# A change to a kernel

A Trainium2 kernel in raw Bass. Each change is traced through the code before it is run; then its result is given, and at the end why.

## The inputs

From the reference program:

~~~python
kernel_name = 'mk_cond_seq_d2_seqx_r4_374a93'
~~~

The reference program's inputs, by name, type and shape:

~~~text
x: float32 [16, 256, 256]
cond_1024: float32 [16, 256]
mask_BxS_bf0: bool [16, 256]
L0_cond_Wqkv: float32 [256, 768]
L0_cond_Wproj: float32 [256, 256]
L0_cond_bproj: float32 [256]
L0_cond_W1: float32 [256, 1024]
L0_cond_b1: float32 [1024]
L0_cond_W2: float32 [1024, 256]
L0_cond_b2: float32 [256]
L0_cond_g1: float32 [256]
L0_cond_be1: float32 [256]
L0_cond_g2: float32 [256]
L0_cond_be2: float32 [256]
L0_cond_Wada: float32 [256, 1536]
L0_cond_bada: float32 [1536]
L1_cond_w_adaln1: float32 [512, 256]
L1_cond_b_adaln1: float32 [512]
L1_cond_w_adaln2: float32 [512, 256]
L1_cond_b_adaln2: float32 [512]
L1_cond_wq: float32 [256, 256]
L1_cond_bq: float32 [256]
L1_cond_wk: float32 [256, 256]
L1_cond_bk: float32 [256]
L1_cond_wv: float32 [256, 256]
L1_cond_bv: float32 [256]
L1_cond_wo: float32 [256, 256]
L1_cond_bo: float32 [256]
L1_cond_w1: float32 [1024, 256]
L1_cond_b1: float32 [1024]
L1_cond_w2: float32 [256, 1024]
L1_cond_b2: float32 [256]
~~~

## The kernel

This version passes the check below. Parts that the changes do not touch are left out, as marked.

~~~python
import concourse.bass as bass
from concourse import mybir
from contextlib import ExitStack
LAYERS, B, T, D = 2, 16, 256, 256
H, HD = 16, 16
F = 4 * D
P = 128
NF, NM, NT = D // P, F // P, T // P
EPS = 1e-5
SCALE = HD ** -0.5
BIG = -1e30
LOWEST = -3.0e38
GROUP = 4
NG = H // GROUP
SLOTS = H // 2
# ... lines 16 to 25 stand in the diff
COLS, _at = {}, 0
for _name, _n in [("g1", NF), ("be1", NF), ("g2", NF), ("be2", NF), ("b1_0", NM),
                  ("bada", 6 * NF), ("bada1", 4 * NF), ("bqk", 2 * NF), ("bv", NF), ("b1_1", NM)]:
    COLS[_name] = (_at, _n)
# ... lines 30 to 33 left out
ROWS_IN = ["bproj", "b2_0", "bo", "b2_1", "gate_attn", "gate_mlp"]
class Step:
    def __init__(self, const):
        self.const = const
    def __sub__(self, k):
        return Step(self.const - k)
    def within(self, n):
        return 0 <= self.const < n
    def mod(self, m):
        return self.const % m
    def half(self):
        return Step(self.const // 2)
    def count(self, each, plus=0):
        v = self.const * each + plus
        return v if v > 0 else None
# ... lines 49 to 62 left out
def build(nc, x_in, cond_in, mask_in, wa_in, w1_in, w2_in, ada0_in, ada1_in, cols_in, rows_in, ident_in,
# ... lines 64 to 66 left out
    with ExitStack() as ctx:
        def sb(name, shape, dt=fp32):
            return ctx.enter_context(nc.sbuf_tensor(name, shape, dt))
        def bank(name):
            return ctx.enter_context(nc.psum_tensor(name, [P, 512], fp32))
        def sem(name):
            return ctx.enter_context(nc.semaphore(name))
        x_sb = sb("x_sb", [P, B * NT * D])
# ... lines 75 to 83 left out
        q_stack = sb("q_stack", [P, SBUFS, 2 * SLOTS, T], f32r)
        k_stack = sb("k_stack", [P, SBUFS, SLOTS, T], f32r)
        v_sb = sb("v_sb", [P, VBUFS, NT, H, 32])
        probs = sb("probs", [P, 8, 512])
        stats = sb("stats", [P, 2, NT, 6])
        mv = sb("mv", [P, 2, NT, 2])
        rstd = sb("rstd", [P, 2, NT])
        xn = sb("xn", [P, 2, NT, D])
# ... lines 92 to 94 left out
        q_split, k_split = qk_split[:, 0], qk_split[:, 1]
        maxima = sb("maxima", [P, 2, NT, H])
        negmax = sb("negmax", [P, 2, NT, 2, H], f32r)
        negmaxT = sb("negmaxT", [P, NT, 32])
        o_sb = sb("o_sb", [P, 2, NG, T])
        rsum = sb("rsum", [P, 2, H])
        packed = sb("packed", [P, NF, D])
        attnT = sb("attnT", [P, 2, NF, T], f32r)
        y_sb = sb("y_sb", [P, NT, D])
# ... lines 104 to 109 left out
        turned = o_flat[:, 0:H * T // 4].rearrange("p (f k n) -> p f k n", f=NF, n=32)
        attnT_full = o_flat[:, H * T // 4:][:, 0:NF * T].rearrange("p (f n) -> p f n", f=NF)
# ... lines 112 to 119 left out
        cond, silu, sig, mod0, mod1 = (in_probs(n * B).rearrange("p (j b) -> p j b", b=B)
# ... lines 121 to 125 left out
        ada0 = probs_flat[:, 0:NF * 6 * D].rearrange("p (f n) -> p f n", f=NF)
        ada1 = v_flat[:, v_flat.shape[1] // 2:][:, 0:NF * 4 * D].rearrange("p (f n) -> p f n", f=NF)
        wa_raw = [w[:, 0:NF * 4 * D].rearrange("p (f n) -> p f n", f=NF) for w in (o_flat, v_flat)]
        wo_raw = y_sb[:]
# ... lines 130 to 137 left out
        y_m = probs[:, 4:6].rearrange("p b (i n) -> p b i n", i=NT)
# ... lines 139 to 141 left out
        mv_m = sb("mv_m", [P, CT, 2])
        rstd_m = sb("rstd_m", [P, CT])
        half_power = sb("half_power", [P, CT])
        wm_dram = [nc.dram_tensor(f"w{i}_dram", shape, fp32, kind="Internal").ap()
# ... lines 146 to 155 stand in the diff
        late_loaded = sem("late_loaded")
        x_loaded = [sem(f"x_loaded{i}") for i in range(7)]
        wa_loaded = sem("wa_loaded")
        wa_high, wa_split = sem("wa_high"), sem("wa_split")
# ... lines 160 to 165 left out
        stack_set = [sem(f"stack_set{i}") for i in range(SBUFS)]
        vones_set = sem("vones_set")
        chain = sem("chain")
        expneg = sem("expneg")
        silu_ready = sem("silu_ready")
        mods_ready = sem("mods_ready")
        bv_spread = sem("bv_spread")
        setup_done = sem("setup_done")
# ... lines 174 to 185 left out
        xT_ready = sem("xT_ready")
        xm_high = sem("xm_high")
        xmT_ready = sem("xmT_ready")
        q_ready = sem("q_ready")
        k_ready = sem("k_ready")
        v_ready = sem("v_ready")
        q_hi = sem("q_hi")
        k_hi = sem("k_hi")
        q_lo = sem("q_lo")
        k_lo = sem("k_lo")
        v_copied = sem("v_copied")
        q_stacked = sem("q_stacked")
        k_stacked = sem("k_stacked")
# ... lines 199 to 215 left out
        y_copied = sem("y_copied")
# ... lines 217 to 235 left out
        NCH = B * T // CH
        AHEAD = 2
# ... lines 238 to 241 left out
        GATE_AT = ROWS_IN.index("gate_attn") * D
        VEC_LOADS, LATE_LOADS, STACK_LOADS = 3, 8, 6
        MAX_LOADS = P // 32
# ... lines 245 to 251 stand in the diff
        def xrows(b, tiles, first=0):
            at = b.count(NT * D, first * D)
            return x_sb[:, bass.ds(0 if at is None else at, tiles * D)]
        def in_layer(layer, b):
            return b - (-B * layer)
        def stack_of(g):
            return g.const % B % SBUFS
        def v_due(layer, t, only):
            if layer == 0 and t.const == AHEAD:
                return only is None
            return active(layer, t, only)[1].within(B)
        def active(layer, t, only):
# ... lines 264 to 267 left out
            if only == "project":
                return off, a, off, off, off
            if t.const == AHEAD:
# ... lines 271 to 273 left out
        def _(sp):
            def row(name):
                at = ROWS_IN.index(name)
                return rows_in[at:at + 1, :]
            xt = x_in.rearrange("(t p) d -> p t d", p=P)
            def load_x(i):
                at = slice(X_PARTS[i] * NT, X_PARTS[i + 1] * NT)
                sp.dma_start(x_sb[:].rearrange("p (t d) -> p t d", d=D)[:, at], xt[:, at, :])\
# ... lines 282 to 285 left out
            for dst, src in [(ada0[:, :, 0:EARLY], ada0_in[:, :, 0:EARLY]), (ident[:], ident_in)]:
                sp.dma_start(dst, src).then_inc(vec_loaded, 16)
            sp.dma_start(wa_raw[0], wa_in[0]).then_inc(wa_loaded, 16)
            load_x(1)
            for dst, src in [(ada0[:, :, EARLY:], ada0_in[:, :, EARLY:]),
# ... lines 291 to 294 left out
                sp.dma_start(dst, src).then_inc(late_loaded, 16)
            def stage_mlp_weights(layer, which, half):
                dst, src = wm_dram[which][layer], (w1_in, w2_in)[which][layer]
                n = dst.shape[1] // 2
                at = slice(half * n, (half + 1) * n)
                sp.dma_start(dst[:, at], src[:, at]).then_inc(wm_staged, 16)
            def load_mlp_weights(layer):
                sp.wait_ge(wm_staged, 16 * 8)
                for dst, src in ((w1_raw, wm_dram[0]), (w2_raw, wm_dram[1])):
                    sp.dma_start(dst, src[layer]).then_inc(wm_loaded, 16)
# ... lines 305 to 321 left out
            def load_gates(b, kind):
                at = b.count(1)
# ... lines 324 to 326 left out
            def when(sem, value):
                wait_apart(sp, sem, value, sp_passed)
            def restack(into, split, g, parts, done):
                for half in (0, 1):
                    for row, e in enumerate(parts):
                        p = HALF * half + HD * row
                        first = SLOTS * half if into is q_stack else 0
# ... lines 334 to 337 left out
            def step(layer, t, only=None):
                n, a, b, c, d = active(layer, t, only)
                if c.within(B):
                    g = in_layer(layer, c)
                    when(negmax_turned, g.count(1, 1))
                    rows = q_stack[ROW_MAX:ROW_MAX + 2, stack_of(g)].bitcast(fp32)\
                        .rearrange("e s (i b n) -> e s i b n", i=NT, n=32)
                    for blk in range(P // 32):
                        sp.dma_start(rows[:, :, :, blk], negmaxT[32 * blk:32 * (blk + 1)])\
                            .then_inc(max_loaded[g.mod(2)], 16)
                if a.within(B):
                    g = in_layer(layer, a)
                    par = g.mod(2)
                    if layer == 1 and a.const < SBUFS:
                        sp.wait_ge(st_ready, H * B)
                    else:
                        when(st_ready, g.count(H, H - SBUFS * H))
                    if layer == 1 and a.const == 1:
                        sp.wait_ge(m_h, NM * NCH)
                        constant_rows(1)
                    when(q_lo, g.count(1, 1))
                    restack(q_stack, q_split, g, (0, 1, 0), q_stacked)
                    if layer == 1 and a.const == 1:
                        sp.wait_ge(m_y, 2 * NCH - 1)
                        ones_rows(1)
                    if layer == 1 or a.const > 1:
                        when(k_lo, g.count(1, 1))
                        restack(k_stack, k_split, g, (0, 0, 1), k_stacked)
                    if layer == 1:
                        at = a.count(1)
                        row = mask_dram[bass.ds(0 if at is None else at, 1), :].unsqueeze(1)\
                            .to_broadcast((1, SLOTS, T))
                        sp.dma_start(k_stack[ROW_MASK:ROW_MASK + 1, stack_of(g)].bitcast(fp32), row)\
                            .then_inc(mask_loaded[par], 16)
                if layer == 0 and c.within(B):
                    if c.const == 0:
                        store_tables()
                    when(x_added, c.count(1, -1))
                    load_gates(c, 0)
            step(0, Step(1), "project")
            step(0, Step(2), "project")
            for layer in range(LAYERS):
                for t in steps(B, AHEAD, 5):
                    if layer == 0 and t.const == 2:
                        load_x(2)
                    step(layer, t)
# ... lines 384 to 390 left out
                if layer == 0:
                    sp.wait_ge(y_biased, B)
                    sp.dma_start(bias_rows[:, 0], row("b2_0").to_broadcast((P, D))).then_inc(bias_loaded, 16)
                    sp.wait_ge(st_ready, H * B)
                    for first in (0, SLOTS):
                        sp.dma_start(q_stack[ROW_MASK:ROW_MASK + 1, 0, first:first + SLOTS].bitcast(fp32),
                                     k_stack[ROW_MAX:ROW_MAX + 1, 0].bitcast(fp32)).then_inc(stack_set[0], 16)
                    sp.wait_ge(stack_set[0], 2 + 32)
                    for c in steps(NCH, 0, 1):
                        for i in range(2):
# ... lines 401 to 403 left out
                            else:
                                when(m_added, b.count(1, -1))
# ... lines 406 to 411 left out
                    step(1, Step(1), "project")
                    step(1, Step(2), "project")
# ... lines 414 to 418 left out
            for i in range(NCH):
                when(m_added, i * 2 + (2 * NCH + 2))
# ... lines 421 to 425 left out
        def _(pe):
            mm, transpose = nc.tensor.matmul, nc.tensor.transpose
            pe.wait_ge(vec_loaded, 16 * VEC_LOADS)
            pe.wait_ge(silu_ready, 1)
            def columns(bank, at, weights, first, rows):
                for f in range(NF):
                    last = mm(bank[:, at * B:(at + 1) * B], weights[:, f, first:first + P], rows[:, f],
# ... lines 433 to 439 stand in the diff
                    pe.wait_ge(late_loaded, 16 * LATE_LOADS)
                if s < 2 * NF:
                    last = columns(o_bank, s, ada0, COLUMN_PARTS[2] * D + s * P, silu)
                elif s < 6 * NF:
                    last = columns(o_bank, s, ada1, (s - 2 * NF) * P, cond)
                elif s < 6 * NF + len(GATE_PARTS):
                    n = s - 6 * NF
                    part = GATE_PARTS[n]
                    for f in range(NF):
                        last = mm(st_bank[0][0:B, n * D:(n + 1) * D], silu[:, f], ada0[:, f, part * D:(part + 1) * D],
                                  start=(f == 0), stop=(f == NF - 1))
                elif s == 6 * NF + len(GATE_PARTS):
                    pe.wait_ge(bv_spread, 1)
                    for f in range(NF):
                        last = mm(st_bank[1][:, 0:D], bv_wide[:, f], wo_raw[:, f], start=(f == 0), stop=(f == NF - 1))
                if s in (6 * NF - 1, 6 * NF + len(GATE_PARTS)):
                    last.then_inc(mods_ready, 1)
            TERMS = [(0, 0), (1, 0), (0, 1)]
            def product(dst, weights, rows, f, tiles):
                for n, (i, j) in enumerate(TERMS):
# ... lines 460 to 480 stand in the diff
                parity, blk = head_place(h)
                q = q_stack[0:ROW_MAX, stack_of(g), SLOTS * parity + blk]
                k = k_stack[0:ROW_MAX, stack_of(g), blk]
                if h == 0:
                    buf = stack_of(g)
                    if layer == 0 and g.const < SBUFS:
                        pe.wait_ge(stack_set[buf], 2)
                    if layer == 1 and g.const - B < SBUFS:
                        pe.wait_ge(stack_set[buf], 2 + 16 * (2 if buf == 0 else 4))
                    pe.wait_ge(q_stacked, g.count(16 * STACK_LOADS, 16 * STACK_LOADS))
                    pe.wait_ge(k_stacked, g.count(16 * STACK_LOADS, 16 * STACK_LOADS))
                    if layer == 1:
# ... lines 493 to 499 stand in the diff
                    mm(bank[:, P:3 * P], q[:, P:T], k, start=True, stop=False)
                    last = mm(bank[:, 0:P], q[:, 0:P], k[:, 0:P], start=False, stop=True)
                else:
                    for i in range(NT):
                        last = mm(bank[:, i * T:(i + 1) * T], q[:, i * P:(i + 1) * P], k, start=True, stop=True)
                last.then_inc(s_ready, 1)
            def scoresT(layer, g, h):
# ... lines 507 to 509 left out
                if h == 0:
                    pe.wait_ge(max_loaded[g.mod(2)], g.half().count(MAX_LOADS * 16, MAX_LOADS * 16))
                    if g.const == 0:
                        pe.wait_ge(setup_done, 3)
                wait(pe, exp_done, g.count(H, h - 1))
                bank = st_bank[h % 2]
                if layer == 0:
                    mm(bank[:, 0:T], k[:, 0:P], q, start=True, stop=False)
                    mm(bank[:, 2 * P:3 * P], k[:, P:T], q[:, P:T], start=False, stop=False)
                    last = mm(diagonal(bank), tri16[:], ident16[:].unsqueeze(1).to_broadcast((P, 2, P)),
                              start=False, stop=True)
                else:
                    for i in range(NT):
                        last = mm(bank[:, i * T:(i + 1) * T], k[:, i * P:(i + 1) * P], q, start=True, stop=True)
                last.then_inc(st_ready, 1)
            def attend(layer, g, r):
                pe.wait_ge(exp_done, g.count(H, GROUP * (r + 1)))
                if r == 0:
                    pe.wait_ge(v_copied, g.count(1, 1))
# ... lines 529 to 531 left out
                at = r % 2 * T
                first = P if layer == 0 else 0
                for kt in range(NT):
                    for j in range(GROUP):
                        h = GROUP * r + j
                        lo = first if kt else 0
                        last = mm(o_bank[32 * j:32 * j + 32, at + lo:at + T], v_sb[:, g.mod(VBUFS), kt, h, :],
                                  probs[:, h % 8, kt * T:kt * T + T - lo], start=(kt == 0), stop=(kt == NT - 1),
                                  tile_position=(0, 32 * j), skip_group_check=True)
                last.then_inc(pv_done, 1)
            def step(layer, t, only=None):
                n, a, b, c, d = active(layer, t, only)
                gn, ga, gb, gc, gd = (in_layer(layer, s) for s in (n, a, b, c, d))
                for s in range(H):
                    if b.within(B):
                        scores(layer, gb, s)
                    if s < LAG and d.within(B):
                        scoresT(layer, gd, s + H - LAG)
                    if s >= LAG and c.within(B):
                        scoresT(layer, gc, s - LAG)
                    if s == SLOT["xT"] and n.within(B):
                        pe.wait_ge(xn_ready, gn.count(1, 1))
                        bank = take(layer, t, "xT")
                        for f in range(NF):
                            for i in range(NT):
                                last = transpose(bank[:, f * T + i * P:f * T + (i + 1) * P],
                                                 xn[:, gn.mod(2), i, f * P:(f + 1) * P], ident[:])
                        last.then_inc(xT_ready, 1)
                    for name, first, ready in (("q", 0, q_ready), ("k", D, k_ready)):
                        if s in SLOT[name] and a.within(B):
                            m = SLOT[name].index(s)
                            if m == 0:
                                bank = take(layer, t, name)
# ... lines 565 to 571 stand in the diff
                        i = SLOT["v"].index(s)
# ... lines 573 to 579 stand in the diff
                                           [wa[:, e, f, 2 * D:3 * D] for e in range(2)], f, NF)
                        if i == NT - 1:
                            last.then_inc(v_ready, 1)
                    if s in SLOT["proj"] and d.within(B):
                        i = SLOT["proj"].index(s)
# ... lines 585 to 591 stand in the diff
                                           [wa[:, e, f, 3 * D:4 * D] for e in range(2)], f, NF)
                        if i == NT - 1:
                            last.then_inc(proj_ready, 1)
                    if s in PV_SLOT:
                        r = PV_SLOT.index(s)
                        g, on = (gc, c) if LAG + 5 + GROUP * r < H else (gd, d)
# ... lines 598 to 603 left out
                    if layer == 0 and t.const == AHEAD and only is None:
                        set_up(s)
            def project(bank, g, first, m):
                at = first + m * P
                for f in range(NF):
                    last = product(bank[:, m * T:(m + 1) * T], [wa[:, e, f, at:at + P] for e in range(2)],
                                   [xmT[:, g.mod(2), e, f, :] for e in range(2)], f, NF)
                return last
            def chunk_transposes(layer, a):
                ga = a - (-NCH * layer)
                pe.wait_ge(m_xn, ga.count(1, 1))
                for f in range(NF):
                    if a.const == 0:
                        pe.wait_ge(max_done, H * B * (layer + 1))
                    if a.const == 1:
                        pe.wait_ge(m_gelu, NM * NCH * layer + 6 + f)
                    wait(pe, m_xhigh, ga.count(2, f - 1))
                    for i in range(CT):
                        last = transpose(s_bank[f][:, i * P:(i + 1) * P], xn_m[:, i, f * P:(f + 1) * P], ident[:])
                    last.then_inc(m_xT, 1)
            def hidden(layer, b, m):
                gb = b - (-NCH * layer)
                first = b.const == 0
                if m == 0:
                    pe.wait_ge(m_xmT, gb.count(2, 2))
                if first:
                    pe.wait_ge(w1_split, NM * layer + m + 1)
                if first and m in (3, 4):
                    pe.wait_ge(exp_done, H * B * (layer + 1) - (4 - m))
                elif first:
# ... lines 634 to 636 left out
                bank = h_bank(b, m)
                for f in range(NF):
                    last = product(bank[:, :], [w1[:, e, f, m * P:(m + 1) * P] for e in range(2)],
                                   [xmT_m[:, e, f, :] for e in range(2)], f, NF)
                last.then_inc(m_h, 1)
            def mlp_step(layer, t):
                a, b = t, t - 1
                gb = b - (-NCH * layer)
                first = b.const == 0
                ahead = layer == 0 and t.const == MLP_END
                sooner = layer == 0 and t.const == MLP_END - 1
                if not first:
# ... lines 649 to 652 left out
                if ahead:
                    step(1, Step(1), "project")
                    step(1, Step(1), "new")
                for i in range(2):
                    wait(pe, m_ycopied, gb.count(2, i - 1))
                    for k in range(NT):
                        for m in range(NM):
                            if i == 0 and k == 0:
                                pe.wait_ge(m_hT, gb.count(NM, m + 1))
                                if first:
# ... lines 663 to 667 left out
                    if sooner and i == 0:
                        step(1, Step(0), "new")
                    if ahead and i == 0:
                        step(1, Step(2), "project")
            step(0, Step(0), "new")
            pe.wait_ge(setup_done, 1)
            step(0, Step(1), "project")
            step(0, Step(1), "new")
            step(0, Step(2), "project")
            for layer in range(LAYERS):
                for t in steps(B, AHEAD, 5):
                    step(layer, t)
# ... lines 680 to 682 left out
        def _(act):
# ... lines 684 to 686 left out
            act.wait_ge(setup_done, 1)
            cq = COLS["bqk"][0]
            def step(layer, t, only=None):
                n, a, b, c, d = active(layer, t, only)
                gn, ga, gc, gd = (in_layer(layer, s) for s in (n, a, c, d))
                def exponentials(g, h):
                    if g.const == 0 and h == 0:
                        act.wait_ge(setup_done, 3)
                    act.wait_ge(st_ready, g.count(H, h + 1))
                    wait(act, pv_done, g.count(NG, h // GROUP - 1))
                    n = 3 * P if layer == 0 else 4 * P
                    activation(probs[:, h % 8, 0:n], st_bank[h % 2][:, 0:n], ACT.Exp, scale=SCALE)\
                        .then_inc(exp_done, 1)
                def high(ready, done, stacked, bank, split, first):
                    act.wait_ge(ready, ga.count(1, 1))
                    wait(act, stacked, ga.count(16 * STACK_LOADS))
                    if layer == 0:
                        activation(split[:, 0], bank[:].rearrange("p (f n) -> p f n", f=NF), ACT.Copy)\
                            .then_inc(done, 1)
                    else:
                        for f in range(NF):
                            last = activation(split[:, 0, f], bank[:, f * T:(f + 1) * T], ACT.Identity,
                                              bias=cols[:, cq + first + f:cq + first + f + 1])
                        last.then_inc(done, 1)
                for s in range(H):
                    if s < LAG and d.within(B):
                        exponentials(gd, s + H - LAG)
# ... lines 714 to 722 stand in the diff
                            for row, e in enumerate((0, 0, 1)):
                                p = HALF * half + HD * row
                                act.dma_start(k_stack[p:p + HD, stack_of(ga)].bitcast(fp32)
                                              .rearrange("d (i f) n -> d i (f n)", f=NF),
                                              k_split[64 * half:64 * half + 64, e].bitcast(fp32)
                                              .rearrange("p f n -> p (f n)")).then_inc(k_stacked, 16)
                    if s == SLOT["v"][1] and v_due(layer, t, only):
                        ga = in_layer(layer, t - 1)
                        act.wait_ge(v_ready, ga.count(1, 1))
                        wait(act, pv_done, ga.count(NG, NG - VBUFS * NG))
# ... lines 733 to 739 stand in the diff
                        wait(act, proj_ready, gd.count(1))
                        if gd.const == 0:
                            act.wait_ge(mask_stored, 16)
                        activation(attnT[:, 0], attnT_full, ACT.Copy).then_inc(attnT_hi, 1)
# ... lines 744 to 750 stand in the diff
                        if f == 0:
                            act.wait_ge(xT_ready, gn.count(1, 1))
# ... lines 753 to 759 stand in the diff
                    if t.const == ATTN_END - 2 and 4 <= s < 4 + NM:
                        m = s - 4
                        if m == 0:
                            act.wait_ge(st_ready, H * (B * layer + B - 2))
                            act.wait_ge(wm_loaded, 32 * (layer + 1))
                        at = slice(m * P, (m + 1) * P)
                        activation(w1[:, 0, :, at], w1_raw[:, :, at], ACT.Copy).then_inc(w1_high, 1)
# ... lines 767 to 777 left out
            def chunk_modulated(layer, a, tiles=range(NF)):
                ga = a - (-NCH * layer)
                xm_full_m = xm_of[a.const > 0]
                for f in tiles:
                    act.wait_ge(m_xT, ga.count(2, f + 1))
                    wait(act, m_xmT, ga.count(2, f - 1))
                    if a.const == 1 and f == 0:
                        act.wait_ge(pv_done, NG * B * (layer + 1))
                    if a.const == 0 and f == 0:
                        act.wait_ge(pv_done, NG * (B * layer + B - 3))
                        act.wait_ge(q_stacked, 16 * STACK_LOADS * B * (layer + 1))
                        act.wait_ge(k_stacked, 16 * STACK_LOADS * B * (layer + 1))
                    for dst in (xm_full_m[:, f], xmT_m[:, 0, f]):
                        for k in range(2):
                            at = slice(k * T, (k + 1) * T)
                            batch = Step(a.const * 2 + k)
                            last = activation(dst[:, at], s_bank[f][:, at], ACT.Identity,
                                              scale=tab(layer, A2, f, batch), bias=tab(layer, B2, f, batch))
                    last.then_inc(m_xhigh, 1)
            def mlp_step(layer, t):
# ... lines 798 to 804 left out
                if layer == 0 and t.const == 2:
                    act.wait_ge(proj_ready, B)
                    act.wait_ge(wa_loaded, 32)
                    for f in range(NF):
                        activation(wa[:, 0, f], wa_raw[1][:, f], ACT.Copy).then_inc(wa_high, 1)
                if layer == 0 and t.const == MLP_END - 1:
                    step(1, Step(0), "new")
                if layer == 0 and t.const == MLP_END:
                    step(1, Step(1), "project")
                    step(1, Step(1), "new")
                    step(1, Step(2), "project")
            step(0, Step(0), "new")
            step(0, Step(1), "project")
            step(0, Step(1), "new")
            step(0, Step(2), "project")
            for layer in range(LAYERS):
                for t in steps(B, AHEAD, 5):
# ... lines 822 to 824 left out
                    step(layer, t)
# ... lines 826 to 828 left out
        def _(dve):
# ... lines 830 to 835 left out
            def split(dst, src, high, last_high, low):
                v.tensor_copy(dst[0], src).then_inc(high, 1)
                dve.wait_ge(high, last_high)
                v.tensor_tensor(dst[1], src, dst[0], ALU.subtract).then_inc(low, 1)
# ... lines 840 to 842 left out
            def col(name, n, first=0):
                at = COLS[name][0] + first
                return cols[:, at:at + n].unsqueeze(2).to_broadcast((P, n, B))
            def kind(layer, k):
                return table[layer][:, k * NF * B:(k + 1) * NF * B].rearrange("p (f b) -> p f b", f=NF)
            def set_up_first():
                dve.wait_ge(expneg, 1)
                link(v.tensor_scalar(sig, sig, 1.0, None, ALU.add))
                link(v.reciprocal(sig, sig))
                v.tensor_tensor(silu, sig, cond, ALU.mult).then_inc(silu_ready, 1)
                row_statistics(0, Step(0))
# ... lines 854 to 860 stand in the diff
                                     col("bada", 2 * NF, COLUMN_PARTS[2 * n] * NF), ALU.add))
                shift, scale = mods[:, 0:NF], mods[:, NF:]
                v.scalar_tensor_tensor(out=kind(0, 2 * n), in0=scale, scalar=1.0, in1=col(f"g{n + 1}", NF),
                                       op0=ALU.add, op1=ALU.mult)
                link(v.scalar_tensor_tensor(out=kind(0, 2 * n + 1), in0=scale, scalar=1.0,
                                            in1=col(f"be{n + 1}", NF), op0=ALU.add, op1=ALU.mult))
                return v.tensor_tensor(kind(0, 2 * n + 1), kind(0, 2 * n + 1), shift, ALU.add)
# ... lines 868 to 875 left out
            def set_up_columns():
                dve.wait_ge(mods_ready, 2)
                layer0_columns(1, o_bank, 0)
                link(v.tensor_tensor(mod1, o_bank[:, 2 * NF * B:6 * NF * B].rearrange("p (j b) -> p j b", b=B),
                                     col("bada1", 4 * NF), ALU.add))
                for first, ka, kb in ((0, A1, B1), (2, A2, B2)):
                    v.tensor_scalar(kind(1, ka), mod1[:, first * NF:(first + 1) * NF], 1.0, None, ALU.add)
                    last = v.tensor_copy(kind(1, kb), mod1[:, (first + 1) * NF:(first + 2) * NF])
                last.then_inc(setup_done, 1)
            def set_up_rows():
                dve.wait_ge(mods_ready, 3)
                v.tensor_tensor(gates, st_bank[0][0:B, :], gates, ALU.add).then_inc(gates_ready, 1)
                v.tensor_tensor(bias_rows[:, 1], st_bank[1][:, 0:D], bias_rows[:, 1], ALU.add)\
                    .then_inc(setup_done, 1)
# ... lines 890 to 897 left out
            def normalise(rows, tiles, dst, mean_var, rs, rdy, done, g):
                dve.wait_ge(rdy, g.count(1, 1))
                for i in tiles:
                    last = v.tensor_scalar(dst[:, i, :], rows[:, i * D:(i + 1) * D], mean_var[:, i, 0:1],
# ... lines 902 to 904 left out
            def low(layer, g, ready, done, bank, split, first):
                dve.wait_ge(ready, g.count(1, 1))
                c = COLS["bqk"][0] + first
                if layer == 0:
                    v.tensor_tensor(split[:, 1], bank[:].rearrange("p (f n) -> p f n", f=NF), split[:, 0],
                                    ALU.subtract).then_inc(done, 1)
                else:
                    for f in range(NF):
                        last = v.scalar_tensor_tensor(out=split[:, 1, f], in0=bank[:, f * T:(f + 1) * T],
                                                      scalar=cols[:, c + f:c + f + 1], in1=split[:, 0, f],
                                                      op0=ALU.add, op1=ALU.subtract)
                    last.then_inc(done, 1)
            def row_statistics(layer, n):
                gn = in_layer(layer, n)
# ... lines 919 to 923 left out
                statistics(xrows(n, NT), NT, stats[:, gn.mod(2)], mv[:, gn.mod(2)], stats_part, mv_ready, gn,
                           (xn_ready, gn.count(1, -1)))
            def row_normalise(layer, n):
                gn = in_layer(layer, n)
                wait(dve, xT_ready, gn.count(1, -1))
                if layer and n.const < 2:
                    dve.wait_ge(m_xT, 2 * NCH)
                normalise(xrows(n, NT), range(NT), xn[:, gn.mod(2)], mv[:, gn.mod(2)], rstd[:, gn.mod(2)],
                          rstd_ready, xn_ready, gn)
            def step(layer, t, only=None):
                n, a, b, c, d = active(layer, t, only)
                if layer == 0 and t.const == AHEAD:
                    a = t - 1
                gn, ga, gb, gc, gd = (in_layer(layer, s) for s in (n, a, b, c, d))
                for s in range(H):
                    if b.within(B):
                        if s == 0:
                            wait(dve, negmax_ready, gb.count(1, -1))
                        if layer == 0:
                            wait_apart(dve, s_ready, gb.count(H, s + 1), dve_passed)
                        else:
                            dve.wait_ge(s_ready, gb.count(H, s + 1))
                        bank = s_bank[S_BANK[s]]
                        parity, blk = head_place(s)
                        slot = SLOTS * parity + blk
                        if layer == 0:
                            for i in range(NT):
                                keys = slice(i * P, (2 * i + 1) * P)
                                last = v.tensor_tensor_reduce(
                                    out=bank[:, keys], in0=bank[:, keys], in1=tri_wide[:, T - (i + 1) * P:T],
                                    scale=1.0, scalar=LOWEST, op0=ALU.add, op1=ALU.max,
                                    accum_out=maxima[:, gb.mod(2), i, slot:slot + 1])
                            last.then_inc(max_done, 1)
                        else:
                            v.reduce_max(maxima[:, gb.mod(2), :, slot],
                                         bank[:].rearrange("p (i n) -> p i n", n=T), AX.X).then_inc(max_done, 1)
# ... lines 960 to 970 stand in the diff
                        turn(gd, 1)
                    if s in SCALED and d.within(B):
                        scale(gd, SCALED.index(s))
                    if s == TURN_BACK and d.within(B):
# ... lines 975 to 981 left out
                    if t.const == ATTN_END - 1 and 4 <= s < 8:
                        if s == 4:
                            dve.wait_ge(st_ready, H * (B * layer + B - 1))
# ... lines 985 to 1013 left out
            def negative_maximum(layer, g):
                m, dst = maxima[:, g.mod(2)], negmax[:, g.mod(2)]
                dve.wait_ge(max_done, g.count(H, H))
                wait(dve, negmax_turned, g.count(1))
                v.tensor_scalar(dst[:, :, 0], m, -1.0, None, ALU.mult).then_inc(negmax_hi, 1)
                dve.wait_ge(negmax_hi, g.count(1, 1))
                v.scalar_tensor_tensor(out=dst[:, :, 1], in0=m, scalar=-1.0, in1=dst[:, :, 0],
# ... lines 1021 to 1025 left out
                v.transpose(negmaxT[:].rearrange("p i n -> p (i n)"),
                            dst.bitcast(fp32).rearrange("p i e s -> p (i e s)")).then_inc(negmax_turned, 1)
            def chunk_rows(chunk):
                return xrows(Step(chunk.const * 2), CT)
            def chunk_statistics(layer, a):
                ga = a - (-NCH * layer)
                dve.wait_ge(x_added, ga.count(2, 2))
                statistics(chunk_rows(a), CT, stats_m, mv_m, m_stats, m_mv, ga, (m_xn, ga.count(1)))
            def chunk_normalise(layer, a, tiles):
                ga = a - (-NCH * layer)
                if tiles[0] == 0:
                    if a.const == 0:
                        dve.wait_ge(xT_ready, B * (layer + 1))
                    wait(dve, m_xT, ga.count(2))
                normalise(chunk_rows(a), tiles, xn_m, mv_m, rstd_m, m_rstd, m_xn if tiles[-1] == CT - 1 else None,
                          ga)
# ... lines 1042 to 1053 left out
            def chunk_low(layer, a, tiles=range(NF)):
                ga = a - (-NCH * layer)
                xm_full_m = xm_of[a.const > 0]
                for f in tiles:
                    dve.wait_ge(m_xhigh, ga.count(2, f + 1))
                    v.tensor_tensor(xmT_m[:, 1, f], xm_full_m[:, f], xmT_m[:, 0, f], ALU.subtract)\
                        .then_inc(m_xmT, 1)
            def mlp_step(layer, t):
# ... lines 1062 to 1079 left out
                if ahead:
                    step(1, Step(1), "project")
                for i in range(2):
# ... lines 1083 to 1086 left out
                    v.tensor_tensor(y_m[:, i], y_bank[i][:].rearrange("p (i n) -> p i n", i=NT),
                                    bias_rows[:, 0].unsqueeze(1).to_broadcast((P, NT, D)), ALU.add)\
# ... lines 1089 to 1091 left out
                    if ahead and i == 0:
                        step(1, Step(2), "project")
            for buf in range(SBUFS):
                v.memset(k_stack[96:P, buf].bitcast(fp32), 1.0).then_inc(stack_set[buf], 1)
            set_up_first()
            dve.wait_ge(power_set, 2)
            for layer in range(LAYERS):
                if layer == 0:
                    split_attention_weights()
                    row_statistics(0, Step(1))
                    row_normalise(0, Step(1))
                    step(0, Step(1), "project")
                    set_up_constants()
                for t in steps(B, AHEAD, 5):
                    step(layer, t)
                    if layer == 0 and t.const == AHEAD:
                        set_up_columns()
                        set_up_rows()
                for t in steps(NCH, 1, 2):
                    mlp_step(layer, t)
        @block.gpsimd
        def _(pool):
# ... lines 1114 to 1119 left out
            def inverse_deviation(dst, var, tiles, shifted, g, done):
                g_.tensor_scalar(dst, var, EPS, 1.0, ALU.add, ALU.mult).then_inc(shifted, 1)
                pool.wait_ge(shifted, g.count(1, 1))
                g_.tensor_tensor(dst, dst, half_power[:, 0:tiles], ALU.pow).then_inc(done, 1)
# ... lines 1124 to 1128 left out
            def biased(layer, g):
                pool.wait_ge(y_copied, g.count(1, 1))
                if g.const == 0:
                    pool.wait_ge(setup_done, 3)
                g_.tensor_tensor(y_sb[:], y_sb[:], bias_rows[:, layer].unsqueeze(1).to_broadcast((P, NT, D)),
                                 ALU.add).then_inc(y_biased, 1)
            def output(layer, y, rows, gate, copied, done):
                pool.wait_ge(*copied)
                if layer == 0:
                    pool.wait_ge(gate_loaded[gate[0]], gate[1])
                    g_.tensor_tensor(y, y, gate_rows[:, gate[0]].unsqueeze(1).to_broadcast((P, NT, D)), ALU.mult)\
                        .then_inc(y_gated, 1)
                    pool.wait_ge(y_gated, gate[2])
                g_.tensor_tensor(rows.rearrange("p (i n) -> p i n", i=NT), rows.rearrange("p (i n) -> p i n", i=NT),
# ... lines 1143 to 1147 left out
            def row_deviation(layer, n):
                gn = in_layer(layer, n)
                wait_apart(pool, mv_ready, gn.count(1, 1), pool_passed)
                inverse_deviation(rstd[:, gn.mod(2)], mv[:, gn.mod(2), :, 1], NT, var_shifted, gn, rstd_ready)
            def row_normalise(layer, n):
                gn = in_layer(layer, n)
                wait(pool, xT_ready, gn.count(1, -1))
                pool.wait_ge(rstd_ready, gn.count(1, 1))
                rows = xrows(n, NT)
                for i in range(NT):
# ... lines 1158 to 1160 left out
            def modulated_low(layer, n):
                gn = in_layer(layer, n)
                pool.wait_ge(xm_high, gn.count(1, 1))
                g_.tensor_tensor(xmT[:, gn.mod(2), 1], xm_full[:], xmT[:, gn.mod(2), 0], ALU.subtract)\
                    .then_inc(xmT_ready, 1)
            def step(layer, t, only=None):
                n, a, b, c, d = active(layer, t, only)
                gd = in_layer(layer, d)
                if n.within(B):
                    row_deviation(layer, n)
                if n.within(B) and t.const >= AHEAD:
                    row_normalise(layer, n)
                if t.const in (ATTN_END - 3, ATTN_END):
                    chunk_deviation(layer, Step(t.const // ATTN_END))
                if d.within(B) and t.const not in (ATTN_END - 2, ATTN_END - 1):
                    attention_low(gd)
                if n.within(B):
                    modulated_low(layer, n)
                if t.const == ATTN_END - 2:
                    for m in range(NM):
                        if m == 5:
                            attention_low(gd)
                        at = slice(m * P, (m + 1) * P)
                        pool.wait_ge(w1_high, NM * layer + m + 1)
                        g_.tensor_tensor(w1[:, 1, :, at], w1_raw[:, :, at], w1[:, 0, :, at], ALU.subtract)\
                            .then_inc(w1_split, 1)
                if t.const == ATTN_END - 1:
                    for m in range(NM):
                        if m == 5:
                            attention_low(gd)
                        pool.wait_ge(w2_high, NM * layer + m + 1)
                        g_.tensor_tensor(w2[:, 1, m], w2_raw[:, m], w2[:, 0, m], ALU.subtract).then_inc(w2_split, 1)
                if d.within(B):
                    biased(layer, gd)
                    output(layer, y_sb[:], xrows(d, NT), (gd.mod(2), gd.half().count(16, 16), gd.count(1, 1)),
                           (y_biased, gd.count(1, 1)), x_added)
# ... lines 1197 to 1234 left out
def kernel(**inputs):
# ... lines 1236 to 1241 left out
    def columns(v):
        return v.reshape(-1, P).T
# ... lines 1244 to 1285 left out
~~~

## The check

Each version is built for the chip and then run in the instruction-level simulator with its race detector on. The run must end, and the outputs must be finite and agree with the reference within bounds. A version can fail by a data race, a semaphore race, a deadlock, NaN or inf, wrong values, a read of memory that it has not written, or a refusal by the build. The simulator fills memory that was never written with NaN and refuses most reads of bytes that still belong to an earlier tile. The race detector takes semaphore waits and drains, with what follows from them, as order. Queue order serves between TensorE's matmuls and transposes, except in the row-tile case below; on another engine it does not order a compute instruction's write after an earlier compute instruction's read, whatever the distance. It also counts as data races, when nothing orders them, two engines on one PSUM bank and 32-partition quadrant, reads included; two matmuls from different row tiles of one tiling mode into one bank and quadrant; and two Pool instructions in which different Q7 cores both read or both write the same 16 partitions, the cores being counted from each operand's start partition. A wait on an engine's compute instruction covers its earlier compute instructions. Most reads of SBUF or PSUM bytes last written under another tensor's name are refused, padding included.

## Change 1, to the kernel above

~~~diff
--- before.py
+++ after.py
@@ -16,10 +16,11 @@
 SBUFS = 3
 VBUFS = 4
 LAG = 4
-S_BANK = [h % 3 for h in range(H - 1)] + [1]
+SCORE_BANKS = 4
+S_BANK = [h % SCORE_BANKS for h in range(H)]
 S_AGO = [next(k for k in range(1, H) if S_BANK[h - k] == S_BANK[h]) for h in range(H)]
-SLOT = {"q": (0, 1), "k": (3, 5), "v": (6, 7), "xT": 12, "proj": (13, 15)}
-TURN, SCALED, TURN_BACK, ATTN_HIGH, PROJ_OUT = (14, 6), (4, 8), 9, 10, 15
+SLOT = {"q": (1, 2), "k": (4, 6), "v": (8, 9), "xT": 11, "proj": (14, 15)}
+TURN, SCALED, TURN_BACK, ATTN_HIGH, PROJ_OUT = (14, 7), (4, 8), 9, 10, 15
 PV_SLOT = [(LAG + 5 + GROUP * i) % H for i in range(NG)]
 HALF = 3 * HD
 ROW_MASK, ROW_MAX, ROWS = 2 * HALF, 2 * HALF + 1, 2 * HALF + 3
@@ -146,10 +147,10 @@
                    for i, shape in ((1, (LAYERS, P, NF, F)), (2, (LAYERS, P, NM, D)))]
         gate_dram = nc.dram_tensor("gate_dram", (B, 2 * D), fp32, kind="Internal").ap()
         mask_dram = nc.dram_tensor("mask_dram", (B, T), fp32, kind="Internal").ap()
-        s_bank = [bank(f"s_bank{i}") for i in range(3)]
+        s_bank = [bank(f"s_bank{i}") for i in range(SCORE_BANKS)]
         st_bank = [bank(f"st_bank{i}") for i in range(2)]
         o_bank = bank("o_bank")
-        g_bank = [bank(f"g_bank{i}") for i in range(2)]
+        g_bank = bank("g_bank")
         y_bank = [o_bank, s_bank[2]]
         cond_loaded = sem("cond_loaded")
         vec_loaded = sem("vec_loaded")
@@ -245,7 +246,7 @@
         X_PARTS = (0, 1, 4, 8, 10, 12, 14, B)
         EARLY = 2 * D
         def h_bank(b, m):
-            return (s_bank + st_bank)[m % 5] if b.const == 0 else st_bank[m % 2]
+            return (s_bank[0:3] + st_bank)[m % 5] if b.const == 0 else st_bank[m % 2]
         def tab(layer, kind, f, b):
             at = b.count(1, (kind * NF + f) * B)
             return table[layer][:, bass.ds(0 if at is None else at, 1)]
@@ -433,7 +434,7 @@
                               start=(f == 0), stop=(f == NF - 1))
                 return last
             for j in range(2 * NF):
-                last = columns(g_bank[0], j, ada0, j * P, silu)
+                last = columns(g_bank, j, ada0, j * P, silu)
             last.then_inc(mods_ready, 1)
             def set_up(s):
                 if s == 0:
@@ -460,21 +461,17 @@
                     last = mm(dst, weights[i], rows[j], start=(f == 0 and n == 0),
                               stop=(f == tiles - 1 and n == len(TERMS) - 1))
                 return last
-            USES = [("q", 1, 1, q_lo, 1), ("k", 0, 1, k_lo, 1),
-                    ("v", 1, 1, v_copied, 1), ("xT", 1, 0, xm_high, 1), ("proj", 0, 4, y_copied, 1)]
-            BANK_OF = {u[0]: u[1] for u in USES}
+            USES = [("q", 1, q_lo), ("k", 1, k_lo), ("v", 1, v_copied), ("xT", 0, xm_high), ("proj", 4, y_copied)]
             def take(layer, t, name):
                 at = [u[0] for u in USES].index(name)
-                which = USES[at][1]
                 for back in range(1, 6 * len(USES)):
                     ago, pos = divmod(at - back, len(USES))
-                    user, its, behind, emptied, each = USES[pos]
+                    user, behind, emptied = USES[pos]
                     when = t - (behind - ago)
-                    if its == which and when.within(B):
-                        g = in_layer(layer, when)
-                        pe.wait_ge(emptied, g.count(each, each))
-                        return g_bank[which]
-                return g_bank[which]
+                    if when.within(B):
+                        pe.wait_ge(emptied, in_layer(layer, when).count(1, 1))
+                        return g_bank
+                return g_bank
             def diagonal(bank):
                 return bank[:].rearrange("p (i n) -> p i n", n=P)[:, 0:3:2]
             def scores(layer, g, h):
@@ -493,7 +490,7 @@
                         first = B // 2 * 16
                         pe.wait_ge(mask_loaded[g.mod(2)], g.half().count(16, 16 - first))
                 wait(pe, max_done, g.count(H, h - S_AGO[h] + 1))
-                if layer == 1 and g.const == B and S_BANK[h] == 2 and h < SBUFS:
+                if layer == 1 and g.const == B and h == 2:
                     pe.wait_ge(m_ycopied, 2 * NCH)
                 bank = s_bank[S_BANK[h]]
                 if layer == 0:
@@ -565,7 +562,7 @@
                                 if name == "q":
                                     pe.wait_ge(xmT_ready, ga.count(1, 1))
                                     pe.wait_ge(wa_split, 2 * layer + 1)
-                            last = project(g_bank[BANK_OF[name]], ga, first, m)
+                            last = project(g_bank, ga, first, m)
                             if m == NF - 1:
                                 last.then_inc(ready, 1)
                     if s in SLOT["v"] and v_due(layer, t, only):
@@ -573,7 +570,7 @@
                         ga = in_layer(layer, t - 1)
                         if i == 0:
                             take(layer, t, "v")
-                        bank = g_bank[BANK_OF["v"]]
+                        bank = g_bank
                         for f in range(NF):
                             last = product(bank[:, i * D:(i + 1) * D],
                                            [xmT[:, ga.mod(2), e, f, i * P:(i + 1) * P] for e in range(2)],
@@ -585,7 +582,7 @@
                         if i == 0:
                             pe.wait_ge(attnT_lo, gd.count(1, 1))
                             take(layer, t, "proj")
-                        bank = g_bank[BANK_OF["proj"]]
+                        bank = g_bank
                         for f in range(NF):
                             last = product(bank[:, i * D:(i + 1) * D],
                                            [attnT[:, e, f, i * P:(i + 1) * P] for e in range(2)],
@@ -714,9 +711,9 @@
                     if s >= LAG and c.within(B):
                         exponentials(gc, s - LAG)
                     if s == SLOT["q"][1] and a.within(B):
-                        high(q_ready, q_hi, q_stacked, g_bank[1], q_split, 0)
+                        high(q_ready, q_hi, q_stacked, g_bank, q_split, 0)
                     if s == SLOT["k"][1] and a.within(B):
-                        high(k_ready, k_hi, k_stacked, g_bank[0], k_split, NF)
+                        high(k_ready, k_hi, k_stacked, g_bank, k_split, NF)
                     if s == SLOT["k"][1] and a.within(B) and layer == 0 and a.const < 2:
                         act.wait_ge(k_lo, ga.count(1, 1))
                         for half in (0, 1):
@@ -733,7 +730,7 @@
                         if layer == 0 and ga.const == 2:
                             act.wait_ge(mods_ready, 2)
                         activation(v_sb[:, ga.mod(VBUFS), :, :, 0:HD],
-                                   g_bank[1][:].rearrange("p (i h d) -> p i h d", i=NT, h=H), ACT.Copy)\
+                                   g_bank[:].rearrange("p (i h d) -> p i h d", i=NT, h=H), ACT.Copy)\
                             .then_inc(v_copied, 1)
                     if s == ATTN_HIGH and d.within(B):
                         act.wait_ge(attnT_ready, gd.count(1, 1))
@@ -744,7 +741,7 @@
                     if s == PROJ_OUT and d.within(B):
                         act.wait_ge(proj_ready, gd.count(1, 1))
                         wait(act, x_added, gd.count(1))
-                        activation(y_sb[:], g_bank[0][:].rearrange("p (i n) -> p i n", i=NT), ACT.Copy)\
+                        activation(y_sb[:], g_bank[:].rearrange("p (i n) -> p i n", i=NT), ACT.Copy)\
                             .then_inc(y_copied, 1)
                     if s in (SLOT["xT"], SLOT["xT"] + 1) and n.within(B):
                         f = s - SLOT["xT"]
@@ -753,7 +750,7 @@
                             wait(act, v_ready, gn.count(1, -1))
                             wait(act, xmT_ready, gn.count(1))
                         for dst in (xm_full, xmT[:, gn.mod(2), 0]):
-                            last = activation(dst[:, f], g_bank[1][:, f * T:(f + 1) * T], ACT.Identity,
+                            last = activation(dst[:, f], g_bank[:, f * T:(f + 1) * T], ACT.Identity,
                                               scale=tab(layer, A1, f, n), bias=tab(layer, B1, f, n))
                         if f == NF - 1:
                             last.then_inc(xm_high, 1)
@@ -854,7 +851,7 @@
                 row_normalise(0, Step(0))
                 dve.wait_ge(vec_loaded, 16 * VEC_LOADS)
                 dve.wait_ge(mods_ready, 1)
-                layer0_columns(0, g_bank[0], 0).then_inc(setup_done, 1)
+                layer0_columns(0, g_bank, 0).then_inc(setup_done, 1)
             def layer0_columns(n, bank, at):
                 mods = mod0[:, 2 * n * NF:2 * (n + 1) * NF]
                 link(v.tensor_tensor(mods, bank[:, at * B:(at + 2 * NF) * B].rearrange("p (j b) -> p j b", b=B),
@@ -960,11 +957,11 @@
                     if b.within(B) and s == H - 1:
                         negative_maximum(layer, gb)
                     if s == SLOT["q"][1] and a.within(B):
-                        low(layer, ga, q_hi, q_lo, g_bank[1], q_split, 0)
+                        low(layer, ga, q_hi, q_lo, g_bank, q_split, 0)
                     if s == 3 and n.within(B):
                         row_statistics(layer, n)
                     if s == SLOT["k"][1] and a.within(B):
-                        low(layer, ga, k_hi, k_lo, g_bank[0], k_split, NF)
+                        low(layer, ga, k_hi, k_lo, g_bank, k_split, NF)
                     if s == TURN[0] and c.within(B):
                         turn(gc, 0)
                     if s == TURN[1] and d.within(B):
~~~

### Trace

1. Hunks in order.
 - Constants: `S_BANK` becomes h % 4, `S_AGO` follows. `SLOT` moves q to (1,2), k to (4,6), v to (8,9), xT to 11, proj to (14,15). `TURN` becomes (14,7).
 - Banks: four `s_bank`, one `g_bank` in place of two. `y_bank` still names `s_bank[2]`.
 - `h_bank`: list cut to `s_bank[0:3] + st_bank`.
 - First columns: PE writes set-up columns to the single `g_bank`.
 - `USES`/`take`: one bank, each entry (name, behind, emptied).
 - `scores`: the `m_ycopied` wait is now for h == 2.
 - q, k, v, proj on PE: write `g_bank`.
 - ACT: `high`, the v copy, the y copy and the xT modulation read `g_bank`.
 - DVE: `layer0_columns(0, ...)` and both `low` calls read `g_bank`.

2. PSUM space. Before: 3 + 2 + 1 + 2 = 8 banks. After: 4 + 2 + 1 + 1 = 8 banks of [P, 512] fp32, 2 KiB each. The Trainium skill's PSUM page gives 8 banks per partition, so it fits.

3. Score banks. Does each reuse wait for its reader? With h % 4, `S_AGO[h]` is 4 for every h (negative indices wrap: h = 0 looks at index -4, head 12, bank 0).
 - h = 0, g = 1: max_done >= 16 - 4 + 1 = 13, so head 12 of g = 0 is reduced.
 - h = 7: 16g + 4, covering head 3.
 - h = 15: 16g + 12, covering head 11.
 Each count closes the reuse exactly.

4. Bank 2 and the MLP output. `y_bank[1]` is `s_bank[2]`. The old condition `S_BANK[h] == 2 and h < SBUFS` picked h = 2 alone; the new one picks h == 2. Same head. `h_bank` keeps banks 0, 1, 2, st0, st1, as before. The fourth score bank is outside the MLP lists printed, so nothing there collides.

5. Order of the `take` chain in steady state. Use order in a PE step is q (1), k (4), v (8), xT (11), proj (14), which matches `USES`.
 - t = 8, q: back = 1 gives divmod(-1, 5) = (-1, 4), proj, when = 8 - (4 + 1) = 3. It waits y_copied >= 4, the output of proj in step 7.
 - k: q, when = 7, q_lo >= 8.
 - v: k_lo >= 8.
 - xT: v_copied >= 8.
 - proj: xm_high >= 9.
 DVE's `low` waits on `q_hi`, so q_lo also covers ACT's read. Each wait covers the last reader.

6. Can those waits close a cycle? Middle trip t = 8: PE k at s = 4 needs q_lo; ACT `high` and DVE `low` run at s = 2, behind ACT's exponentials of heads 12 to 14 and DVE's heads 0 to 2, and need q_ready, all issued by PE at s <= 2. v at 8 needs k_lo from s = 6. xT at 11 needs v_copied from ACT s = 9, whose preceding exponential (head 5) needs scoresT from PE s = 9. proj at 14 needs xm_high from ACT s = 12, whose exponential of head 8 needs pv_done for r = 0, issued by PE at s = 9. No cycle shows in the printed lines.

7. `TURN[1]` moves to 7: the attend with r = 3 is at PE slot 5, `SCALED[1]` at 8, `TURN_BACK` at 9. The order 5, 7, 8, 9 stands. The next r = 0 is at slot 9, after DVE's slot 7. The body of `turn` is left out.

8. The start of the kernel, where the chain has no history. PE runs `last = columns(g_bank, j, ada0, j * P, silu)` for j = 0..3, filling columns 0 to 63 of `g_bank`, then `last.then_inc(mods_ready, 1)`. The reader is DVE in `set_up_first`:
 `dve.wait_ge(mods_ready, 1)`, then `layer0_columns(0, g_bank, 0).then_inc(setup_done, 1)`, whose first instruction reads `bank[:, at * B:(at + 2 * NF) * B]`, columns 0 to 63.
 What does PE do next to that bank?

9. PE's next call is `step(0, Step(0), "new")`, and only after it stands `pe.wait_ge(setup_done, 1)`. With n = 0, at s = 11 the lines are `pe.wait_ge(xn_ready, gn.count(1, 1))`, giving xn_ready >= 1, then `bank = take(layer, t, "xT")`.
 take with at = 3, t = 0: back 1 to 3 give v, k, q with when = -1; back 4 gives proj with when = -5; later ones are more negative. No `when.within(B)` holds, so it returns `g_bank` without a wait. The transposes then write `bank[:, f * T + i * P : f * T + (i + 1) * P]`, all 512 columns, over the columns DVE has to read.

10. Does xn_ready >= 1 imply that DVE has read the columns? In `set_up_first` the order is `row_statistics(0, Step(0))`, `row_normalise(0, Step(0))`, then the two waits, then `layer0_columns`. `row_normalise` hands `xn_ready` to `normalise` as its done semaphore, so the increment comes from an instruction in front of the read. A wait on it covers earlier DVE instructions, not the later read. Nothing else printed in a "new" step for n = 0 waits on `setup_done`: scores, scoresT, projections, v, attend, proj and `set_up` are guarded by a, b, c, d or `only is None`. In the old code these were two banks: columns in `g_bank[0]`, xT in `g_bank[1]`, with `take` counting per bank, and setup_done >= 1 was reached before k first took bank 0.

11. Consequence: PE's transposes and DVE's read touch the same bank, quadrants and columns with no semaphore between them. The skill's PSUM page says that a TensorE write and a VectorE access to one bank and quadrant are not arbitrated and must be guarded by a semaphore. If the transposes land first, the shift and scale tables of layer 0 are wrong as well. ACT's wait on `setup_done` guards only ACT. A deadlock does not arise here, since DVE needs nothing more from PE.

12. Weighing: the steady-state rotation, the score banks and the space hold. The first xT against the set-up read of `g_bank` is unordered on every schedule and comes at the very start, so a data race is forecast, ahead of the wrong values it could also yield.

Verdict before the run: it fails with a data race (chance of passing: 4 in 100).

### Result

The version failed with a data race.

~~~text
PsumBankConflict: PSUM bank conflict (core 0): DVE READ(g_bank) and the earlier PE WRITE(g_bank) both use PSUM bank 7, partitions 0-31, and nothing orders them: the earlier instruction is PE instruction #12 and engine DVE is only synchronized with PE instructions through #8.
Prior Instruction I-1005 :  PE Matmult out=[dt.float32@g_bank_set+384:[[512, 128], [1, 128]]] in=[dt.float32@ident_set:[[128, 128], [1, 128]], dt.float32@xn_set+384:[[1024, 128], [1, 128]]] start_tensor_calc=True stop_tensor_calc=True is_transpose=True tile_size=(128, 128) tile_position=(0, 0)  update:S[xT_ready]++1
Current Instruction I-13457 : DVE TensorTensor wait:S[mods_ready]>=1 out=[dt.float32@probs_set+3168:[[4096, 128], [1, 64]]] in=[dt.float32@g_bank_set:[[512, 128], [1, 64]], dt.float32@cols_set+16:[[50, 128], [1, 4], [0, 16]]] op=AluOpType.add  update:S[chain]++1
~~~

## Trying a fix

Step 9 found it: I-1005's transposes of `g_bank` precede PE's `setup_done` wait, while I-13457 reads columns 0-63. Step 6 missed the start: PE's `k` of `Step(2)` needs `q_lo` >= 2, which DVE gives only behind `s_ready` of scores PE likely issues later. Both orders are mended.

~~~diff
--- before.py
+++ after.py
@@ -667,6 +667,6 @@
                     if ahead and i == 0:
                         step(1, Step(2), "project")
+            pe.wait_ge(setup_done, 1)
             step(0, Step(0), "new")
-            pe.wait_ge(setup_done, 1)
             step(0, Step(1), "project")
             step(0, Step(1), "new")
@@ -930,6 +930,4 @@
             def step(layer, t, only=None):
                 n, a, b, c, d = active(layer, t, only)
-                if layer == 0 and t.const == AHEAD:
-                    a = t - 1
                 gn, ga, gb, gc, gd = (in_layer(layer, s) for s in (n, a, b, c, d))
                 for s in range(H):
@@ -1100,4 +1098,5 @@
                     step(0, Step(1), "project")
                     set_up_constants()
+                    step(0, Step(2), "project")
                 for t in steps(B, AHEAD, 5):
                     step(layer, t)
~~~

`setup_done` >= 1 follows DVE's read, which needs only `mods_ready` from PE, so the earlier wait closes the race without a cycle. DVE now finishes q and k of `Step(2)` before it asks for scores, as PE and ACT do, and no count changes. This rests on `active` dropping `a` at `AHEAD`, as layer 1 suggests, and on `set_up_constants` needing nothing later. Left-out lines and other slot moves remain the risk. Chance of passing: 80 in 100.

The patched version passed the check.

The run confirms that the patched version passes in the simulator; it was not run on a chip. Moving `pe.wait_ge(setup_done, 1)` cures the race: DVE's read now comes before the first transposes, and only the overlap of the first transposes with the set-up of layer 0's first tables is given up, since `setup_done` rises at the end of `layer0_columns`. The single bank and the new slots stay. The DVE hunks rest on left-out lines of `active` and `set_up_constants`, as the try says, and no run tested them alone.

## Why change 1 failed

The rule is on the Trainium skill's PSUM page: a TensorE write and a VectorE access to one bank and quadrant are not arbitrated, so a semaphore must order them. Before the change the columns lay in `g_bank[0]` and xT in `g_bank[1]`, so the late wait was harmless. The change put both in one bank and left the first transposes in front of that wait. A chip could be harmed: a collision or, if the transposes land first, overwritten columns and wrong layer-0 tables.

The trace in hindsight. The forecast was right. Steps 8 to 10 decided it.

Step 9, "later ones are more negative": false. Back 5 gives xT with when = -1 after proj's -5; all stay negative, so no wait follows.

Step 6, "No cycle shows in the printed lines", tests t = 8 only. A cycle at the start is likely: before the change k took a bank other than q's and needed no `q_lo` >= 2 from DVE. The patched version also removes that wait on later scores, but no run showed the deadlock, and `active` is partly left out.

Step 7 leaves the body of `turn` unseen.

To carry over. When two PSUM banks are merged into one, check the set-up uses that stand outside the bank rotation: the first rotated write must be ordered after the last set-up read, and a semaphore raised earlier on the reading engine does not give that. Check the rotation's new waits in the start-up steps too, not only in a middle trip.
